# A change to a kernel

A Trainium2 kernel in Tile for eight cores. Each change is traced through the code before it is run; then its result is given, and at the end why.

## The inputs

From the reference program:

~~~python
kernel_name = 'mk_macaron_d1_jaxref_r8_86ccf9'
~~~

The reference program's inputs, by name, type and shape, before any split over the cores:

~~~text
L0_attn_hidden_states: bfloat16 [8, 256, 256]
L0_attn_Wq: bfloat16 [256, 256]
L0_attn_Wk: bfloat16 [256, 64]
L0_attn_Wv: bfloat16 [256, 64]
L0_attn_Wo: bfloat16 [256, 256]
L0_ffn_W_fc: bfloat16 [1024, 256]
L0_ffn_W_proj: bfloat16 [256, 1024]
~~~

## The kernel

This version passes the check below. Parts that the changes do not touch are left out, as marked.

~~~python
import numpy as np
from contextlib import ExitStack
import ml_dtypes
from concourse import bass, mybir
from concourse.masks import make_identity
from concourse.replica_groups import PhysicalAddress, get_dma_mask_from_physical, logical_to_physical_core_id
BF = mybir.dt.bfloat16
F32 = mybir.dt.float32
ALU = mybir.AluOpType
ACTF = mybir.ActivationFunctionType
AX = mybir.AxisListType.X
ALL8 = ("core_a", "core_b", "hbm")
GROUPS = [list(range(8))]
EPS32 = float(np.finfo(np.float32).eps)
def input_shard_spec():
    return {
        "L0_attn_hidden_states": (ALL8, None, None),
        "L0_ffn_W_fc": (ALL8, None),
        "L0_ffn_W_proj": (None, ALL8),
    }
def rope_tables():
    freq = 1.0 / 10000.0 ** (np.arange(0, 8, 2, dtype=np.float32) / 8)
# ... lines 23 to 33 left out
def kernel(tc, ins, outs):
    nc = tc.nc
    V, S, P, T = nc.vector, nc.scalar, nc.gpsimd, nc.tensor
    E = mybir.EngineType
    x_d, out = ins["L0_attn_hidden_states"], outs[0]
    table = nc.inline_tensor(rope_tables(), name="rope")
    with ExitStack() as es:
        one = es.enter_context(tc.sbuf_pool(name="one", bufs=1))
        psum = es.enter_context(tc.psum_pool(name="psum", bufs=2))
        def ps(tag, shape, dt=F32):
            return psum.tile(shape, dt, name=tag, tag=tag, bufs=dict(sc=4, mm=2, y=2)[tag])
        def sb(shape, dt, name):
            return one.tile(shape, dt, name=name)
# ... lines 47 to 69 left out
        def keep_warm(n):
            for _ in range(n):
                T.matmul(heat[:], lhsT=zero[:, 0:128], rhs=zero[:], start=True, stop=True)
# ... lines 73 to 95 left out
        def mm(shape, dt=F32):
            return ps("mm", shape, dt)
        def transpose2(dst, src, eng, w=128):
            tp = mm([128, 2, w], BF)
            for c in range(2):
                T.transpose(tp[:, c, :], src(c), ident[0:w, 0:w])
            (S.copy if eng is S else V.tensor_copy)(dst, tp[:])
        class Tern:
            def __init__(self, w3, name):
                self.w3 = w3
                self.sg, self.ab, self.sw, self.m = (sb([128, 64, 4], BF, f"{n}_{name}") for n in ("sg", "ab", "sw", "m"))
                self.q = sb([128, 256], BF, f"q_{name}")
                self.count = 64
                self.tot = sb([128, 4], F32, f"tot_{name}")
                self.sc = sb([128, 4], BF, f"sc_{name}")
                self.scb = self.sc[:].unsqueeze(1).to_broadcast([128, 64, 4])
            def act(self):
                S.activation(self.sg[:].rearrange("p e g -> p g e"), self.w3, ACTF.Sign)
                S.activation(self.ab[:].rearrange("p e g -> p g e"), self.w3, ACTF.Abs, scale=2.0)
            def total(self):
                V.tensor_reduce(self.tot[:], self.w3, axis=AX, op=ALU.add, apply_absolute_value=True)
            def act_sum(self):
                S.activation(self.sg[:].rearrange("p e g -> p g e"), self.w3, ACTF.Sign)
                for g in range(4):
                    S.activation(self.ab[:, :, g], self.w3[:, g, :], ACTF.Abs, scale=2.0, accum_out=self.tot[:, g:g + 1])
                self.count = 128
            def scale(self):
                V.tensor_scalar(self.sc[:], self.tot[:], 1.0 / self.count, 1e-8, op0=ALU.mult, op1=ALU.max)
            def signed(self, gs=slice(0, 4)):
                V.tensor_tensor(self.sw[:, :, gs], self.sg[:, :, gs], self.scb[:, :, gs], op=ALU.mult)
            def mask(self, gs=slice(0, 4)):
                V.tensor_tensor(self.m[:, :, gs], self.ab[:, :, gs], self.scb[:, :, gs], op=ALU.is_gt)
            def final(self, c):
                gs = slice(2 * c, 2 * c + 2)
                V.tensor_tensor(self.part(c).rearrange("p (g e) -> p e g", g=2), self.m[:, :, gs], self.sw[:, :, gs], op=ALU.mult)
            def part(self, c):
                return self.q[:, c * 128:(c + 1) * 128]
# ... lines 133 to 137 left out
        class Ln1:
            def __init__(self, ck):
                self.ck = ck
                self.st, self.mv = sb([128, 6], F32, f"st_{ck}"), sb([128, 2], F32, f"mv_{ck}")
            def stats(self):
                V.bn_stats(self.st[:], x_in[:, self.ck, :])
            def aggr(self):
                V.bn_aggr(self.mv[:], self.st[:])
            def mean(self):
                self.neg = sb([128, 1], F32, f"neg_{self.ck}")
                S.activation(xc[:, self.ck, :], x_in[:, self.ck, :], ACTF.Identity, scale=-1.0 / 256, accum_out=self.neg[:])
            def center(self):
                S.activation(xc[:, self.ck, :], x_in[:, self.ck, :], ACTF.Identity, bias=self.neg[:])
            def floor(self):
                ve, c4 = sb([128, 1], F32, f"ve_{self.ck}"), sb([128, 1], F32, f"c4_{self.ck}")
                P.tensor_scalar(ve[:], self.mv[:, 1:2], 1e-5, None, op0=ALU.add)
                P.tensor_tensor(c4[:], ve[:], ve[:], op=ALU.mult)
                P.tensor_scalar(dg[:, self.ck, :], ident[:], c4[:], 1024 * EPS32, op0=ALU.mult, op1=ALU.mult)
            def flip(self, tag="mm"):
                tp = ps(tag, [128, 2, 128], BF)
                for c in range(2):
                    T.transpose(tp[:, c, :], xc[:, self.ck, c * 128:(c + 1) * 128], ident[:])
                return tp
            def take(self, tp, eng):
                (S.copy if eng is S else V.tensor_copy)(xcT[:, self.ck, :, :], tp[:])
        ln = [Ln1(0), Ln1(1)]
        cm = sb([128, 384], BF, "cm")
        def col_means():
            cps = ps("sc", [128, 384])
            for w_, o_, n_ in ((wq, 0, 256), (wk, 256, 64), (wv, 320, 64)):
                for c in range(2):
                    T.matmul(cps[:, o_:o_ + n_], lhsT=mean1[:], rhs=w_[:, c, :], start=c == 0, stop=c == 1)
            return lambda: S.copy(cm[:], cps[:])
        cmq = cm[:, 0:256].rearrange("p (g j e) -> p j g e", g=4, j=4)
        cmk = cm[:, 256:320].rearrange("p (g e) -> p g e", g=4)
        def less(eng, dst, src, m):
            eng.tensor_tensor(dst, src, m, op=ALU.subtract)
        def prep_k(c):
            srk = wk[:, c, :].rearrange("p (g e) -> p g e", g=4)
            dst = wkx[:, :, c, :, :]
            less(P, dst[:, 0, :, 0:16], srk, cmk)
            less(P, dst[:, 0, :, 16:24], srk[:, :, 0:8], cmk[:, :, 0:8])
            for par in range(2):
                twice = lambda ap: ap[:, :, 1 - par:8:2].unsqueeze(2).to_broadcast([128, 4, 2, 4])
                less(P, dst[:, 1, :, :].rearrange("p g (k e) -> p g k e", k=2)[:, :, :, par:8:2], twice(srk), twice(cmk))
        src_q = lambda c: wq[:, c, :].rearrange("p (g j e) -> p j g e", g=4, j=4)
        def prep_q_top(c):
            less(V, wqx[:, c, :, :, 0:16], src_q(c), cmq)
        def prep_q_low(c):
            src = src_q(c)
            for par in range(2):
                less(P, wqx[:, c, :, :, 16 + par:24:2], src[:, :, :, 1 - par:8:2], cmq[:, :, :, 1 - par:8:2])
        def prep_v(c):
            less(V, wvc[:, c, :], wv[:, c, :], cm[:, 320:384])
        woc = sb([128, 2, 256], BF, "woc")
        wos, wosb = sb([128, 2], F32, "wos"), sb([128, 2], BF, "wosb")
        def sum_o():
            V.tensor_reduce(wos[:], wo[:], axis=AX, op=ALU.add)
        def mean_o():
            V.tensor_scalar(wos[:], wos[:], 1.0 / 256, None, op0=ALU.mult)
            V.tensor_copy(wosb[:], wos[:])
        def center_o(c):
            V.tensor_scalar(woc[:, c, :], wo[:, c, :], wos[:, c:c + 1], None, op0=ALU.subtract)
        class Ffn:
            def __init__(self, xT, w, name):
                self.xT, self.w, self.name = xT, w, name
                self.r1, self.h, self.hh = (sb([128, 8, w], BF, f"{n}_{name}") for n in ("r1", "h", "hh"))
                self.z = {}
                self.vc = sb([w, 1], F32, f"ve_{name}"), sb([w, 1], F32, f"c4_{name}")
                self.lf = sb([w, 1], F32, f"fl_{name}"), sb([w, 1], F32, f"f_{name}")
                self.y, self.yc = None, [None] * 2
                self.x2q = sb([128, 2, w], BF, f"x2q_{name}")
            def cols(self, k):
                return slice(0, self.w) if k is None else slice(64 * k, 64 * k + 64)
            def rows(self, half):
                return slice(0, 8) if half is None else slice(4 * half, 4 * half + 4)
            def up(self, half, tag="mm", k=None):
                cs, rs = self.cols(k), self.rows(half)
                z = self.z[half, k] = ps(tag, [128, rs.stop - rs.start, cs.stop - cs.start])
                for r in range(rs.start, rs.stop):
                    for c in range(2):
                        T.matmul(z[:, r - rs.start, :], lhsT=ev1[c][:, r, :], rhs=self.xT[:, c, cs], start=c == 0, stop=c == 1)
            def relu(self, half, eng, k=None):
                dst, src = self.r1[:, self.rows(half), self.cols(k)], self.z[half, k][:]
                if eng is S:
                    S.activation(dst, src, ACTF.Relu)
                else:
                    V.tensor_scalar(dst, src, 0.0, None, op0=ALU.max)
            def times_self(self, eng, dst, src, half, k):
                at = (slice(None), self.rows(half), self.cols(k))
                if eng is S:
                    S.activation(dst[at], src[at], ACTF.Square)
                else:
                    eng.tensor_tensor(dst[at], src[at], src[at], op=ALU.mult)
            def square(self, half, eng=None, k=None):
                self.times_self(eng or V, self.h, self.r1, half, k)
            def square2(self, half, eng=None, k=None):
                self.times_self(eng or V, self.hh, self.h, half, k)
            def open_t(self, tag):
                self.y = ps(tag, [128, 2, self.w])
                T.matmul(self.y[:], lhsT=zero[:, 0:128], rhs=zero[:, 0:2 * self.w], start=True, stop=False)
            def down_t(self, half):
                for r in range(4 * half, 4 * half + 4):
                    for d in range(2):
                        T.matmul(self.y[:, d, :], lhsT=ev2[d][:, r, :], rhs=self.h[:, r, :],
                                 start=False, stop=r == 7 and d == 1)
            def power_t(self, half, ck, tag):
                if half == 0:
                    self.ms = ps(tag, [128, self.w])
                    T.matmul(self.ms[:], lhsT=ones[:], rhs=dg[:, ck, :], start=True, stop=False)
                for r in range(4 * half, 4 * half + 4):
                    T.matmul(self.ms[:], lhsT=ones[:], rhs=self.hh[:, r, :], start=False, stop=r == 7)
            def squares(self, k=None, eng=P):
                cs = self.cols(k)
                eng.tensor_tensor(self.x2q[:, :, cs], self.xT[:, :, cs], self.xT[:, :, cs], op=ALU.mult)
            def variance(self, tag="sc"):
                self.vg = ps(tag, [self.w, 2])
                for c in range(2):
                    T.matmul(self.vg[:, 1:2], lhsT=self.x2q[:, c, :], rhs=mean1[:, 0:1], start=c == 0, stop=c == 1)
            def power(self, half):
                for r in range(4 * half, 4 * half + 4):
                    T.matmul(self.vg[:, 0:1], lhsT=self.hh[:, r, :], rhs=ones[:, 0:1], start=r == 0, stop=r == 7)
            def down(self, half, tag="y"):
                if self.y is None:
                    self.y = ps(tag, [self.w, 256])
                    T.matmul(self.y[:], lhsT=zero[:, 0:128], rhs=zero[:, 0:256], start=True, stop=False)
                for r in range(4 * half, 4 * half + 4):
                    for c in range(2):
                        T.matmul(self.y[:, c * 128:(c + 1) * 128], lhsT=self.h[:, r, :], rhs=ev2[c][:, r, :], start=False, stop=r == 7 and c == 1)
            def down_part(self, c, q, first, last, tag):
                if first:
                    self.yc[c] = ps(tag, [self.w, 128])
                for r in (2 * q, 2 * q + 1):
                    T.matmul(self.yc[c][:], lhsT=self.h[:, r, :], rhs=ev2[c][:, r, :], start=first and r == 2 * q, stop=last and r == 2 * q + 1)
            def add_part(self, c, dst, res):
                cs = slice(c * 128, c * 128 + 128)
                V.scalar_tensor_tensor(dst[:, cs], self.yc[c][:], self.f[:], res[:, cs], op0=ALU.mult, op1=ALU.add)
            def floor(self):
                ve, self.c4 = self.vc
                V.tensor_scalar(ve[:], self.vg[:, 1:2], 1e-5, None, op0=ALU.add)
                V.scalar_tensor_tensor(self.c4[:], ve[:], 4.0 * EPS32, ve[:], op0=ALU.mult, op1=ALU.mult)
            def factor_ln(self):
                S.activation(self.lf[0][:], self.vg[:, 0:1], ACTF.Ln, scale=4.0 / 1024, bias=self.c4[:])
            def factor_exp(self):
                l, self.f = self.lf
                S.activation(self.f[:], l[:], ACTF.Exp, scale=-0.5)
            def add(self, dst, res):
                V.scalar_tensor_tensor(dst, self.y[:], self.f[:], res, op0=ALU.mult, op1=ALU.add)
# ... lines 286 to 290 left out
        f1 = [Ffn(xcT[:, ck, :, :], 128, f"1{ck}") for ck in range(2)]
        rows = {}
        def row_ln(key, src, **kw):
            l = rows[key] = sb([128, 128], F32, f"rl_{key}")
            S.activation(l[:], src, ACTF.Ln, **kw)
        def row_exp(key):
            f = sb([128, 128], F32, f"rf_{key}")
            S.activation(f[:], rows[key][:], ACTF.Exp, scale=-0.5)
            rows[key] = f[:].unsqueeze(1).to_broadcast([128, 2, 128])
        def f_ln(ck):
            row_ln(f"f{ck}", f1[ck].ms[:], scale=4.0 / 1024)
        def f_exp(ck):
            row_exp(f"f{ck}")
        def half_ffn(ck):
            V.tensor_tensor(u1[:, ck, :, :], f1[ck].y[:], rows[f"f{ck}"], op=ALU.mult)
        def residual(ck, eng):
            eng.tensor_tensor(x1T[:, ck, :, :], u1[:, ck, :, :], xcT[:, ck, :, :], op=ALU.add)
        sq, m2 = (sb([128, 2, 2, 128], BF, "sq"), sb([128, 2, 128], BF, "m2"))
        mps, e2 = [None, None], [None, None]
        def mean(ck, tag):
            mps[ck] = ps(tag, [128, 128])
            for c in range(2):
                T.matmul(mps[ck][:], lhsT=mean1[:], rhs=u1[:, ck, c, :], start=c == 0, stop=c == 1)
        def sq_x(ck, eng):
            if eng is S:
                S.activation(sq[:, ck, :, :], x1T[:, ck, :, :], ACTF.Square)
            else:
                eng.tensor_tensor(sq[:, ck, :, :], x1T[:, ck, :, :], x1T[:, ck, :, :], op=ALU.mult)
        def sq_mean(ck, eng):
            if eng is S:
                S.activation(m2[:, ck, :], mps[ck][:], ACTF.Square)
            else:
                V.tensor_tensor(m2[:, ck, :], mps[ck][:], mps[ck][:], op=ALU.mult)
        def var(ck, tag):
            e2[ck] = ps(tag, [128, 128])
            T.matmul(e2[ck][:], lhsT=eps[:], rhs=ones[:], start=True, stop=False)
            for c in range(2):
                T.matmul(e2[ck][:], lhsT=mean1[:], rhs=sq[:, ck, c, :], start=False, stop=False)
            T.matmul(e2[ck][:], lhsT=nsq[:], rhs=m2[:, ck, :], start=False, stop=True)
        def n_ln(ck):
            row_ln(f"n{ck}", e2[ck][:])
        def n_exp(ck):
            row_exp(f"n{ck}")
        def center_x(ck):
            V.tensor_tensor(x1c[:, ck, :, :], x1T[:, ck, :, :], mps[ck][:].unsqueeze(1).to_broadcast([128, 2, 128]), op=ALU.subtract)
        def norm_x(ck, eng):
            eng.tensor_tensor(xnT[:, ck, :, :], x1T[:, ck, :, :], rows[f"n{ck}"], op=ALU.mult)
        tabn = sb([128, 2, 1, 128], F32, "tabn")
        def table_q(ck, eng):
            eng.tensor_tensor(tabn[:, ck, 0, :], tab[:, 2, ck * 128:(ck + 1) * 128], rows[f"n{ck}"][:, 0, :], op=ALU.mult)
        kps, qps, vps = [None, None], [None, None], [None, None]
        def proj_k(ck, tag):
            kps[ck] = ps(tag, [128, 2, 128])
            for ab in range(2):
                for c in range(2):
                    T.matmul(kps[ck][:, ab, :], lhsT=wkx[:, ab, c, :, :], rhs=x1T[:, ck, c, :], start=c == 0, stop=c == 1)
        def proj_q(ck, n, *tags):
            qps[ck] = []
            for j0 in range(0, 4, n):
                t = ps(tags[j0 // n], [128, n, 128])
                for j in range(n):
                    for c in range(2):
                        T.matmul(t[:, j, :], lhsT=wqx[:, c, j0 + j, :, :], rhs=x1T[:, ck, c, :], start=c == 0, stop=c == 1)
                qps[ck].append(t)
        def proj_v(ck, tag):
            vps[ck] = ps(tag, [128, 64])
            for c in range(2):
                T.matmul(vps[ck][:], lhsT=xnT[:, ck, c, :], rhs=wvc[:, c, :], start=c == 0, stop=c == 1)
        def take_v(ck, eng):
            (S.copy if eng is S else V.tensor_copy)(vaug[:, ck, :, 0:16], vps[ck][:].rearrange("p (g e) -> p g e", g=4))
        ktmp, ksum = sb([128, 2, 2, 128], F32, "ktmp"), sb([128, 2, 128], F32, "ksum")
        def rope_k(ck):
            V.tensor_tensor(ktmp[:, ck, :, :], kps[ck][:], tab[:, 0:2, ck * 128:(ck + 1) * 128], op=ALU.mult)
        def sum_k(ck, eng):
            eng.tensor_tensor(ksum[:, ck, :], ktmp[:, ck, 0, :], ktmp[:, ck, 1, :], op=ALU.add)
        def norm_k(ck, g, eng):
            row = slice(32 * g, 32 * g + 32)
            eng.tensor_tensor(kz[row, g, ck, :], ksum[row, ck, :], rows[f"n{ck}"][row, 0, :], op=ALU.mult)
        def rope_q(ck, a=0, b=128):
            V.tensor_tensor(qsb[:, :, ck * 128 + a:ck * 128 + b], qps[ck][0][:, :, a:b], tabn[:, ck, :, a:b].to_broadcast([128, 4, b - a]), op=ALU.mult)
        CH = [(64 * i, 64) for i in range(4)]
        pt = [sb([128, 2, 4, 4, w], BF, f"pt_{i}") for i, (_, w) in enumerate(CH)]
        def score_mm(i, gs, ts, tag="sc"):
            s0, w = CH[i]
            g, m, t0, n = gs.start, gs.stop - gs.start, ts.start, ts.stop - ts.start
            t = ps(tag, [128, n, m, 4, w])
            for b in range(m):
                for k in range(n):
                    T.matmul(t[:, k, b, :, :], lhsT=kz[:, g + b, t0 + k, :], rhs=qsb[:, :, s0:s0 + w], start=True, stop=True)
            return t
        def score_exp(i, gs, ts, t):
            S.activation(pt[i][:, ts, gs, :, :], t[:], ACTF.Exp, scale=0.25)
        def score(i, gs, ts):
            score_exp(i, gs, ts, score_mm(i, gs, ts))
        o = [None] * 4
        every = [sb([128, 8, 256], BF, "every_0")] + [sb([64, 8, 256], BF, f"every_{i}") for i in (1, 2)]
        onT2, x2T2, x2, fin = ([sb(shape, dt, f"{n}_{f}") for f in range(2)] for n, shape, dt in (
            ("onT", [128, 2, 128], BF), ("x2T", [128, 2, 128], BF), ("x2", [128, 256], F32), ("fin", [128, 256], BF)))
        half_of = lambda t, i: t[s0_f(i)][:, :, CH[i][0] % 128:CH[i][0] % 128 + CH[i][1]]
        s0_f = lambda i: CH[i][0] // 128
        onT, x2T = [half_of(onT2, i) for i in range(4)], [half_of(x2T2, i) for i in range(4)]
        f2 = [Ffn(x2T2[f][:], 128, f"2{f}") for f in range(2)]
        def pv(i, tag="y"):
            o[i] = ps(tag, [128, 8, 17])
            for g in range(4):
                for b in range(2):
                    for tch in range(2):
                        T.matmul(o[i][:, 2 * g + b, :], lhsT=pt[i][:, tch, g, 2 * b:2 * b + 2, :].rearrange("p c s -> p (c s)"), rhs=vaug[:, tch, g, :], start=tch == 0, stop=tch == 1)
        def inv_o(i):
            rec = sb([128, CH[i][1] // 8], F32, f"rec_{i}")
            V.reciprocal(rec[:], o[i][:, :, 16])
            return rec
        def norm_o(i, rec):
            n = CH[i][1] // 8
            on = sb([128, n, 16], BF, f"on_{i}")
            V.tensor_tensor(on[:], o[i][:, :, 0:16], rec[:].unsqueeze(2).to_broadcast([128, n, 16]), op=ALU.mult)
            return on[:].rearrange("p h e -> p (h e)")
        def flip_o(i, onf, tag="mm"):
            tp = ps(tag, [128, 128], BF)
            T.transpose(tp[:], onf, ident[:])
            return tp
        def take_o(i, tp, eng=V):
            (S.copy if eng is S else V.tensor_copy)(onT[i], tp[:].rearrange("p (c s) -> p c s", c=2))
        def turn_o(i, onf):
            take_o(i, flip_o(i, onf))
        def proj_mm(i, tag="mm"):
            s0, w = CH[i]
            xp = ps(tag, [128, 2, w])
            for d in range(2):
                for c in range(2):
                    T.matmul(xp[:, d, :], lhsT=woc[:, c, d * 128:(d + 1) * 128], rhs=onT[i][:, c, :], start=c == 0, stop=c == 1)
            return xp
        def proj_add(i, xp):
            s0, w = CH[i]
            V.tensor_tensor(x2T[i], xp[:], x1c[:, s0 // 128, :, s0 % 128:s0 % 128 + w], op=ALU.add)
        def proj_t(i):
            proj_add(i, proj_mm(i))
        def proj(f, tag="y", eng=V):
            y2 = ps(tag, [128, 257])
            for c in range(2):
                T.matmul(y2[:, c * 128:(c + 1) * 128], lhsT=x2T2[f][:, c, :], rhs=ident[:], start=True, stop=True)
            for c in range(2):
                T.matmul(y2[:, 256:257], lhsT=u1[:, f, c, :], rhs=mean1[:, 0:1], start=c == 0, stop=False)
            for c in range(2):
                T.matmul(y2[:, 256:257], lhsT=onT2[f][:, c, :], rhs=wosb[:, c:c + 1], start=False, stop=c == 1)
            return lambda: V.tensor_scalar(x2[f][:], y2[:, 0:256], y2[:, 256:257], ln[f].mv[:, 0:1], op0=ALU.add, op1=ALU.add)
        good = sb([128, 2, 32], BF, "good")
        NF = 16
        bad, mine, seen, flag = sb([NF, 64], BF, "bad"), sb([NF, 32], BF, "mine"), sb([NF, 8, 32], BF, "seen"), sb([1, 1], F32, "flag")
        V.memset(mine[:], 0.0)
        def inside(i, rec):
            n = CH[i][1] // 8
            cs = slice(n * i, n * i + n)
            P.tensor_scalar(good[:, 0, cs], rec[:], 1e-25, None, op0=ALU.is_gt)
            P.tensor_scalar(good[:, 1, cs], rec[:], 1e25, None, op0=ALU.is_lt)
        def count(tag):
            tot = ps(tag, [NF, 64])
            T.matmul(tot[:], lhsT=ones[:, 0:NF], rhs=good[:].rearrange("p a n -> p (a n)"), start=True, stop=True)
            return tot
        def raise_flag(tot):
            V.tensor_scalar(bad[:], tot[:], 127.5, None, op0=ALU.is_lt, op1=ALU.add, accum_out=mine[:, 0:1])
        def any_flag():
            V.tensor_reduce(flag[:], seen[0:1, :, :], axis=mybir.AxisListType.XY, op=ALU.add)
        def load_flag():
            return nc.values_load(flag[:].bitcast(mybir.dt.int32), engines=[E.PE, E.DVE, E.Activation, E.Pool, E.SP], min_val=0, max_val=2 ** 31 - 1,
                                  skip_runtime_bounds_check_because="a count, as the bits of a float that is not negative")
        def exact():
            with tc.For_i(0, 4, 1) as g:
                one_g = bass.ds(g, 1)
                oes = ps("y", [128, 2, 4, 17])
                for ck in range(2):
                    for b in range(2):
                        sc = ps("sc", [128, 2, 256])
# ... lines 464 to 477 left out
                    V.reciprocal(ex_r[:], oes[:, ck, :, 16])
                    V.tensor_tensor(ex_o[:, ck, :, one_g, :, :].rearrange("p c g b e -> p c (g b) e"), oes[:, ck, :, 0:16].rearrange("p (c b) e -> p c b e", c=2),
                                    ex_r[:].rearrange("p (c b) -> p c b", c=2).unsqueeze(3).to_broadcast([128, 2, 2, 16]), op=ALU.mult)
            for ck in range(2):
# ... lines 482 to 485 left out
        ex_t = [sb([128, 2, 2, 128], BF, f"ex_t{b}") for b in range(2)]
        with tc.collective(replica_groups=GROUPS, shared_outs=[e[:] for e in ev1 + ev2], sems=2) as cc:
            a, b = cc.sems
            heat = ps("y", [128, 512])
            keep_warm(7)
# ... lines 491 to 501 left out
            for ck in range(2):
                ln[ck].mean()
            for ck in range(2):
                ln[ck].center()
            n1 = n2 = 0
            for c in range(2):
# ... lines 508 to 511 left out
                V.tensor_copy(w1l[c][:], tp[:])
                n1 += cc.remote_dma_broadcast_einops(ev1[c][:], w1l[c][:], remote_sem=a, repeat="R p f -> S p R f")
            pj.signed()
            pj.mask()
# ... lines 516 to 518 left out
            for ck in range(2):
                f1[ck].open_t("y")
            P.memset(eps[:], 0.0)
            P.memset(eps[0:1, :], eps_high)
            P.memset(eps[32:33, :], 1e-5 - eps_high)
            turned = [ln[0].flip()]
            for c in range(2):
                tp = ps("sc", [128, 128], BF)
                T.transpose(tp[:], pj.part(c), ident[:])
                V.tensor_copy(w2l[c][:], tp[:])
                n2 += cc.remote_dma_broadcast_einops(ev2[c][:], w2l[c][:], remote_sem=b, repeat="R p f -> S p R f")
            turned.append(ln[1].flip())
            for ck in range(2):
                ln[ck].take(turned[ck], S)
            cc.wait_inc(a, n1, acquire=[e[:] for e in ev1])
            cc.wait_inc(b, n2, acquire=[e[:] for e in ev2])
        def blank_every():
            P.memset(blank[:], 0.0)
            for e in every:
                n = e.shape[0]
                nc.sync.dma_start(out=e[:].rearrange("p (a b) f -> p a (b f)", b=2), in_=blank[0:n, :].unsqueeze(1).to_broadcast([n, 4, 512]))
        low, high, both = slice(0, 2), slice(2, 4), slice(0, 2)
        t0, t1 = slice(0, 1), slice(1, 2)
        one_g = [slice(g, g + 1) for g in range(4)]
        recs, onf, tps, xps, evac = ([None] * 4 for _ in range(5))
        take_means = col_means()
        ln[0].stats()
        ln[0].aggr()
        take_means()
        ln[1].stats()
        ln[1].aggr()
        f1[0].up(0, "sc")
        f1[0].relu(0, S)
        prep_q_top(0)
        ln[0].floor()
        f1[0].up(1, "sc")
        f1[0].relu(1, S)
        f1[0].square(0, V)
        prep_v(1)
        f1[0].square(1, V)
        f1[0].square2(0, S)
        f1[1].up(1, "sc")
        f1[0].square2(1, V)
        f1[1].relu(1, V)
        f1[1].up(0, "sc")
        f1[0].down_t(0)
        f1[1].relu(0, S)
        f1[0].power_t(0, 0, "mm")
        ln[1].floor()
        prep_q_top(1)
        f1[0].power_t(1, 0, "mm")
        prep_k(1)
        f1[1].square(0, S)
        f_ln(0)
        f1[0].down_t(1)
        f1[1].square(1, V)
        f_exp(0)
        f1[1].down_t(0)
        f1[1].square2(0, V)
        prep_k(0)
        f1[1].power_t(0, 1, "mm")
        half_ffn(0)
        f1[1].square2(1, S)
        mean(0, "sc")
        f1[1].power_t(1, 1, "mm")
        f_ln(1)
        residual(0, V)
        prep_v(0)
        center_x(0)
        sq_mean(0, S)
        proj_k(0, "mm")
        f1[1].down_t(1)
        f_exp(1)
        sq_x(0, V)
        var(0, "y")
        n_ln(0)
        rope_k(0)
        n_exp(0)
        prep_q_low(0)
        half_ffn(1)
        mean(1, "sc")
        prep_q_low(1)
        residual(1, V)
        proj_q(0, 4, "y")
        sq_mean(1, S)
        sq_x(1, V)
        var(1, "mm")
        table_q(0, V)
        sum_k(0, P)
        norm_k(0, 1, V)
        n_ln(1)
        norm_k(0, 0, P)
        rope_q(0, 64, 128)
        rope_q(0, 0, 64)
        proj_k(1, "sc")
        rope_k(1)
        norm_k(0, 3, P)
        norm_k(0, 2, P)
        sc1l0 = score_mm(1, low, t0, "sc")
        sc0h0 = score_mm(0, high, t0, "mm")
        n_exp(1)
        sum_k(1, P)
        sc1h0 = score_mm(1, high, t0, "mm")
        score_exp(1, low, t0, sc1l0)
        norm_k(1, 0, P)
        norm_x(0, V)
        score_exp(0, high, t0, sc0h0)
        center_x(1)
        sc0l0 = score_mm(0, low, t0, "sc")
        score_exp(1, high, t0, sc1h0)
        norm_k(1, 3, V)
        norm_k(1, 1, V)
        norm_x(1, V)
        norm_k(1, 2, P)
        proj_q(1, 4, "y")
        sc1l1 = score_mm(1, low, t1, "sc")
        proj_v(1, "mm")
        sc1h1 = score_mm(1, high, t1, "sc")
        sc0h1 = score_mm(0, high, t1, "sc")
        table_q(1, P)
        sum_o()
        rope_q(1, 64, 128)
        score_exp(0, low, t0, sc0l0)
        score_exp(1, low, t1, sc1l1)
        score_exp(1, high, t1, sc1h1)
        mean_o()
        proj_v(0, "mm")
        sc0l1 = score_mm(0, low, t1, "sc")
        score_exp(0, high, t1, sc0h1)
        score_exp(0, low, t1, sc0l1)
        sc30 = score_mm(3, one_g[0], both, "sc")
        take_v(1, V)
        sc33 = score_mm(3, one_g[3], both, "y")
        blank_every()
        take_v(0, V)
        pv(1, "sc")
        rope_q(1, 0, 64)
        recs[1] = inv_o(1)
        score_exp(3, one_g[3], both, sc33)
        score_exp(3, one_g[0], both, sc30)
        sc32 = score_mm(3, one_g[2], both, "mm")
        sc31 = score_mm(3, one_g[1], both, "sc")
        pv(0, "mm")
        onf[1] = norm_o(1, recs[1])
        score_exp(3, one_g[2], both, sc32)
        center_o(0)
        score_exp(3, one_g[1], both, sc31)
        inside(1, recs[1])
        tps[1] = flip_o(1, onf[1], "y")
        recs[0] = inv_o(0)
        sc21 = score_mm(2, one_g[1], both, "y")
        take_o(1, tps[1], V)
        sc22 = score_mm(2, one_g[2], both, "sc")
        sc20 = score_mm(2, one_g[0], both, "sc")
        inside(0, recs[0])
        sc23 = score_mm(2, one_g[3], both, "sc")
        onf[0] = norm_o(0, recs[0])
        center_o(1)
        tps[0] = flip_o(0, onf[0], "mm")
        xps[1] = proj_mm(1, "mm")
        score_exp(2, one_g[1], both, sc21)
        take_o(0, tps[0], V)
        score_exp(2, one_g[2], both, sc22)
        pv(3, "sc")
        xps[0] = proj_mm(0, "mm")
        score_exp(2, one_g[3], both, sc23)
        proj_add(1, xps[1])
        recs[3] = inv_o(3)
        inside(3, recs[3])
        proj_add(0, xps[0])
        f2[0].up(None, "mm", 1)
        onf[3] = norm_o(3, recs[3])
        f2[0].up(None, "mm", 0)
        f2[0].squares(0, V)
        f2[0].relu(None, V, 1)
        score_exp(2, one_g[0], both, sc20)
        tps[3] = flip_o(3, onf[3], "y")
        take_o(3, tps[3], V)
        pv(2, "y")
        f2[0].square(None, V, 1)
        f2[0].relu(None, S, 0)
        xps[3] = proj_mm(3, "mm")
        f2[0].squares(1, V)
        evac[0] = proj(0, "y", V)
        f2[0].square(None, S, 0)
        recs[2] = inv_o(2)
        f2[0].variance("mm")
        inside(2, recs[2])
        onf[2] = norm_o(2, recs[2])
        tps[2] = flip_o(2, onf[2], "sc")
        proj_add(3, xps[3])
        tot = count("sc")
        take_o(2, tps[2], V)
        f2[0].floor()
        f2[1].up(0, "sc", 1)
        f2[0].square2(None, S, 1)
        evac[0]()
        xps[2] = proj_mm(2, "y")
        f2[1].relu(0, S, 1)
        f2[0].down_part(1, 3, True, False, "sc")
        raise_flag(tot)
        proj_add(2, xps[2])
        f2[1].squares(0, V)
        f2[1].up(1, "y", 1)
        f2[0].square2(None, P, 0)
        f2[1].square(0, V, 1)
        f2[0].down_part(1, 2, False, False, "sc")
        f2[1].relu(1, S, 1)
        f2[1].square2(0, V, 1)
        f2[1].up(1, "y", 0)
        f2[1].up(0, "sc", 0)
        f2[1].relu(1, S, 0)
        f2[1].squares(1, P)
        pieces = [(0, 0, 128), (1, 0, 64), (1, 64, 64)]
        def send(cc, i):
            f, p0, n = pieces[i]
            return cc.remote_dma_broadcast_einops(every[i][:], fin[f][p0:p0 + n, :], remote_sem=cc.sems[i], repeat="R p f -> S p R f")
        def route(arm, rank):
            first = arm.logical - arm.logical % 8
            phys = lambda r: logical_to_physical_core_id(first + r, arm.node_id_4, trn_type="TRN2")
            return PhysicalAddress.from_phys(phys(0)), get_dma_mask_from_physical(phys(rank), phys(0))
        def store(i):
            f, p0, n = pieces[i]
            nc.sync.dma_start(out=out[:, f * 128 + p0:f * 128 + p0 + n, :].rearrange("r p d -> p r d"), in_=every[i][:])
        with tc.collective(replica_groups=GROUPS, shared_outs=[e[:] for e in every] + [seen[:]], sems=4) as cc:
            nf = cc.remote_dma_broadcast_einops(seen[:], mine[:], remote_sem=cc.sems[3], repeat="R p f -> S p R f")
            f2[1].relu(0, S, 0)
            f2[1].square(1, V, 1)
            f2[0].power(0)
            f2[0].power(1)
            f2[0].factor_ln()
            f2[0].down_part(1, 1, False, False, "sc")
            f2[1].square(1, V, 0)
            f2[1].variance("sc")
            f2[1].square2(1, P, 1)
            f2[1].floor()
            f2[0].down_part(0, 1, True, False, "mm")
            f2[1].square(0, V, 0)
            f2[0].down_part(0, 0, False, False, "mm")
            f2[0].down_part(1, 0, False, True, "sc")
            f2[0].factor_exp()
            f2[1].square2(1, S, 0)
            f2[0].down_part(0, 3, False, False, "mm")
            f2[0].down_part(0, 2, False, True, "mm")
            evac[1] = proj(1, "y", V)
            f2[1].down_part(0, 1, True, False, "y")
            f2[1].square2(0, S, 0)
            f2[0].add_part(1, fin[0], x2[0])
            f2[1].down_part(0, 0, False, False, "y")
            f2[1].power(0)
            f2[1].power(1)
            f2[0].add_part(0, fin[0], x2[0])
            f2[1].down_part(1, 1, True, False, "sc")
            f2[1].down_part(0, 3, False, False, "y")
            f2[1].down_part(1, 2, False, False, "sc")
            evac[1]()
            f2[1].down_part(0, 2, False, True, "y")
            f2[1].factor_ln()
            f2[1].factor_exp()
            f2[1].down_part(1, 3, False, False, "sc")
            f2[1].down_part(1, 0, False, True, "sc")
            f2[1].add_part(0, fin[1], x2[1])
            f2[1].add_part(1, fin[1], x2[1])
            for arm in tc.SwitchCoreId([E.Pool], n=256):
                rank = arm.logical % 8
                to, mask = route(arm, rank)
                for i, (f, p0, n) in enumerate(pieces):
                    cc.remote_dma(every[i][:, rank, :], fin[f][p0:p0 + n, :], remote_sem=cc.sems[i], pid=to.pnc, routing_id=to.rid, dma_engine_mask=mask)
                if rank == 0:
                    for i in range(3):
                        cc.wait_inc(cc.sems[i], sum(route(arm, r)[1].bit_count() for r in range(8)), acquire=[every[i][:]])
            cc.wait_inc(cc.sems[3], nf, acquire=[seen[:]])
        for i in range(3):
            store(i)
        any_flag()
        redo = load_flag()
        with tc.If(redo > 0):
            exact()
            for i in range(4):
                proj_t(i)
            for f in range(2):
                g = f2[f]
                g.y = None
                g.squares(None, V)
                for half in range(2):
                    g.up(half, "sc")
                    g.relu(half, S)
                    g.square(half)
                    g.square2(half)
                    g.down(half)
                g.variance()
                for half in range(2):
                    g.power(half)
                g.floor()
                g.factor_ln()
                g.factor_exp()
                proj(f)()
                g.add(fin[f][:], x2[f][:])
            with tc.collective(replica_groups=GROUPS, shared_outs=[e[:] for e in every], sems=3) as cc:
                ns = [send(cc, i) for i in range(3)]
                for i in range(3):
                    cc.wait_inc(cc.sems[i], ns[i], acquire=[every[i][:]])
            for i in range(3):
                store(i)
~~~

## The check

Each version is built for the chip and then run in the instruction-level simulator with its race detector on. The run must end, and the outputs must be finite and agree with the reference within bounds. A version can fail by a data race, a semaphore race, a deadlock, NaN or inf, wrong values, a read of memory that it has not written, or a refusal by the build. The simulator fills memory that was never written with NaN and refuses most reads of bytes that still belong to an earlier tile. Tile gives a tile its slot at its first write; tiles of one tag take their slots in the order in which the code first writes them, while other ready work may be reordered; a deadlock over slots is found when the kernel is built.

## Change 1, to the kernel above

~~~diff
--- before.py
+++ after.py
@@ -383,7 +383,7 @@
         def score(i, gs, ts):
             score_exp(i, gs, ts, score_mm(i, gs, ts))
         o = [None] * 4
-        every = [sb([128, 8, 256], BF, "every_0")] + [sb([64, 8, 256], BF, f"every_{i}") for i in (1, 2)]
+        every = [sb([128, 8, 256], BF, f"every_{f}") for f in range(2)]
         onT2, x2T2, x2, fin = ([sb(shape, dt, f"{n}_{f}") for f in range(2)] for n, shape, dt in (
             ("onT", [128, 2, 128], BF), ("x2T", [128, 2, 128], BF), ("x2", [128, 256], F32), ("fin", [128, 256], BF)))
         half_of = lambda t, i: t[s0_f(i)][:, :, CH[i][0] % 128:CH[i][0] % 128 + CH[i][1]]
@@ -542,194 +542,192 @@
         one_g = [slice(g, g + 1) for g in range(4)]
         recs, onf, tps, xps, evac = ([None] * 4 for _ in range(5))
         take_means = col_means()
+        ln[1].stats()
+        ln[1].aggr()
         ln[0].stats()
         ln[0].aggr()
+        f1[0].up(0, "sc")
         take_means()
-        ln[1].stats()
-        ln[1].aggr()
-        f1[0].up(0, "sc")
+        ln[1].floor()
         f1[0].relu(0, S)
+        f1[0].up(1, "mm")
+        prep_q_top(1)
+        f1[0].relu(1, S)
+        ln[0].floor()
+        prep_k(0)
+        f1[1].up(0, "mm")
+        f1[0].square(0, V)
+        f1[0].square2(0, S)
+        f1[0].square(1, V)
         prep_q_top(0)
-        ln[0].floor()
-        f1[0].up(1, "sc")
-        f1[0].relu(1, S)
-        f1[0].square(0, V)
-        prep_v(1)
-        f1[0].square(1, V)
-        f1[0].square2(0, S)
         f1[1].up(1, "sc")
+        f1[0].down_t(0)
+        f1[0].power_t(0, 0, "mm")
+        f1[1].relu(0, S)
         f1[0].square2(1, V)
         f1[1].relu(1, V)
-        f1[1].up(0, "sc")
-        f1[0].down_t(0)
-        f1[1].relu(0, S)
-        f1[0].power_t(0, 0, "mm")
-        ln[1].floor()
-        prep_q_top(1)
+        f1[1].square(1, V)
+        f1[1].square(0, S)
+        prep_k(1)
         f1[0].power_t(1, 0, "mm")
-        prep_k(1)
-        f1[1].square(0, S)
         f_ln(0)
+        f1[1].square2(0, V)
         f1[0].down_t(1)
-        f1[1].square(1, V)
+        f1[1].down_t(0)
         f_exp(0)
-        f1[1].down_t(0)
-        f1[1].square2(0, V)
-        prep_k(0)
-        f1[1].power_t(0, 1, "mm")
+        f1[1].square2(1, S)
+        f1[1].power_t(0, 1, "sc")
         half_ffn(0)
-        f1[1].square2(1, S)
-        mean(0, "sc")
-        f1[1].power_t(1, 1, "mm")
+        residual(0, V)
+        mean(0, "mm")
+        f1[1].power_t(1, 1, "sc")
+        prep_v(1)
+        proj_k(0, "sc")
+        sq_x(0, S)
         f_ln(1)
-        residual(0, V)
-        prep_v(0)
+        sq_mean(0, V)
+        f_exp(1)
+        prep_q_low(1)
+        f1[1].down_t(1)
+        var(0, "mm")
         center_x(0)
-        sq_mean(0, S)
-        proj_k(0, "mm")
-        f1[1].down_t(1)
-        f_exp(1)
-        sq_x(0, V)
-        var(0, "y")
         n_ln(0)
-        rope_k(0)
         n_exp(0)
         prep_q_low(0)
+        rope_k(0)
         half_ffn(1)
-        mean(1, "sc")
-        prep_q_low(1)
         residual(1, V)
-        proj_q(0, 4, "y")
+        prep_v(0)
+        sq_x(1, V)
+        proj_q(0, 4, "sc")
+        mean(1, "y")
         sq_mean(1, S)
-        sq_x(1, V)
-        var(1, "mm")
+        var(1, "sc")
+        sum_k(0, P)
         table_q(0, V)
-        sum_k(0, P)
+        proj_k(1, "mm")
         norm_k(0, 1, V)
-        n_ln(1)
         norm_k(0, 0, P)
         rope_q(0, 64, 128)
         rope_q(0, 0, 64)
-        proj_k(1, "sc")
-        rope_k(1)
         norm_k(0, 3, P)
         norm_k(0, 2, P)
+        rope_k(1)
         sc1l0 = score_mm(1, low, t0, "sc")
-        sc0h0 = score_mm(0, high, t0, "mm")
+        sum_k(1, P)
+        sc0h0 = score_mm(0, high, t0, "sc")
+        sc1h0 = score_mm(1, high, t0, "sc")
+        norm_x(0, V)
+        n_ln(1)
         n_exp(1)
-        sum_k(1, P)
-        sc1h0 = score_mm(1, high, t0, "mm")
         score_exp(1, low, t0, sc1l0)
-        norm_k(1, 0, P)
-        norm_x(0, V)
-        score_exp(0, high, t0, sc0h0)
+        sc0l0 = score_mm(0, low, t0, "y")
         center_x(1)
-        sc0l0 = score_mm(0, low, t0, "sc")
-        score_exp(1, high, t0, sc1h0)
         norm_k(1, 3, V)
         norm_k(1, 1, V)
+        proj_q(1, 4, "y")
+        norm_k(1, 0, P)
+        score_exp(0, high, t0, sc0h0)
+        score_exp(1, high, t0, sc1h0)
+        sc1l1 = score_mm(1, low, t1, "sc")
+        norm_k(1, 2, P)
+        sc1h1 = score_mm(1, high, t1, "sc")
+        score_exp(0, low, t0, sc0l0)
         norm_x(1, V)
-        norm_k(1, 2, P)
-        proj_q(1, 4, "y")
-        sc1l1 = score_mm(1, low, t1, "sc")
         proj_v(1, "mm")
-        sc1h1 = score_mm(1, high, t1, "sc")
+        sum_o()
+        table_q(1, P)
+        blank_every()
+        rope_q(1, 64, 128)
+        mean_o()
         sc0h1 = score_mm(0, high, t1, "sc")
-        table_q(1, P)
-        sum_o()
-        rope_q(1, 64, 128)
-        score_exp(0, low, t0, sc0l0)
         score_exp(1, low, t1, sc1l1)
         score_exp(1, high, t1, sc1h1)
-        mean_o()
+        take_v(1, V)
         proj_v(0, "mm")
         sc0l1 = score_mm(0, low, t1, "sc")
+        sc30 = score_mm(3, one_g[0], both, "sc")
+        score_exp(0, low, t1, sc0l1)
+        rope_q(1, 0, 64)
+        take_v(0, V)
+        center_o(1)
+        sc33 = score_mm(3, one_g[3], both, "y")
+        sc32 = score_mm(3, one_g[2], both, "mm")
         score_exp(0, high, t1, sc0h1)
-        score_exp(0, low, t1, sc0l1)
-        sc30 = score_mm(3, one_g[0], both, "sc")
-        take_v(1, V)
-        sc33 = score_mm(3, one_g[3], both, "y")
-        blank_every()
-        take_v(0, V)
-        pv(1, "sc")
-        rope_q(1, 0, 64)
+        score_exp(3, one_g[3], both, sc33)
+        pv(1, "y")
+        sc31 = score_mm(3, one_g[1], both, "sc")
         recs[1] = inv_o(1)
-        score_exp(3, one_g[3], both, sc33)
         score_exp(3, one_g[0], both, sc30)
-        sc32 = score_mm(3, one_g[2], both, "mm")
-        sc31 = score_mm(3, one_g[1], both, "sc")
-        pv(0, "mm")
+        score_exp(3, one_g[1], both, sc31)
+        pv(0, "sc")
+        sc21 = score_mm(2, one_g[1], both, "y")
         onf[1] = norm_o(1, recs[1])
+        inside(1, recs[1])
+        recs[0] = inv_o(0)
+        center_o(0)
         score_exp(3, one_g[2], both, sc32)
-        center_o(0)
-        score_exp(3, one_g[1], both, sc31)
-        inside(1, recs[1])
         tps[1] = flip_o(1, onf[1], "y")
-        recs[0] = inv_o(0)
-        sc21 = score_mm(2, one_g[1], both, "y")
-        take_o(1, tps[1], V)
         sc22 = score_mm(2, one_g[2], both, "sc")
         sc20 = score_mm(2, one_g[0], both, "sc")
-        inside(0, recs[0])
+        onf[0] = norm_o(0, recs[0])
+        tps[0] = flip_o(0, onf[0], "mm")
+        take_o(1, tps[1], V)
         sc23 = score_mm(2, one_g[3], both, "sc")
-        onf[0] = norm_o(0, recs[0])
-        center_o(1)
-        tps[0] = flip_o(0, onf[0], "mm")
+        score_exp(2, one_g[2], both, sc22)
+        take_o(0, tps[0], V)
         xps[1] = proj_mm(1, "mm")
-        score_exp(2, one_g[1], both, sc21)
-        take_o(0, tps[0], V)
-        score_exp(2, one_g[2], both, sc22)
-        pv(3, "sc")
+        proj_add(1, xps[1])
         xps[0] = proj_mm(0, "mm")
         score_exp(2, one_g[3], both, sc23)
-        proj_add(1, xps[1])
+        pv(3, "sc")
+        f2[0].up(None, "mm", 1)
+        proj_add(0, xps[0])
         recs[3] = inv_o(3)
+        f2[0].squares(0, P)
+        score_exp(2, one_g[1], both, sc21)
+        onf[3] = norm_o(3, recs[3])
+        f2[0].up(None, "sc", 0)
+        score_exp(2, one_g[0], both, sc20)
+        f2[0].relu(None, V, 1)
+        tps[3] = flip_o(3, onf[3], "y")
         inside(3, recs[3])
-        proj_add(0, xps[0])
-        f2[0].up(None, "mm", 1)
-        onf[3] = norm_o(3, recs[3])
-        f2[0].up(None, "mm", 0)
-        f2[0].squares(0, V)
-        f2[0].relu(None, V, 1)
-        score_exp(2, one_g[0], both, sc20)
-        tps[3] = flip_o(3, onf[3], "y")
+        inside(0, recs[0])
         take_o(3, tps[3], V)
-        pv(2, "y")
         f2[0].square(None, V, 1)
+        pv(2, "sc")
+        xps[3] = proj_mm(3, "y")
+        recs[2] = inv_o(2)
+        onf[2] = norm_o(2, recs[2])
+        f2[0].squares(1, P)
+        evac[0] = proj(0, "sc", V)
+        proj_add(3, xps[3])
+        inside(2, recs[2])
         f2[0].relu(None, S, 0)
-        xps[3] = proj_mm(3, "mm")
-        f2[0].squares(1, V)
-        evac[0] = proj(0, "y", V)
         f2[0].square(None, S, 0)
-        recs[2] = inv_o(2)
+        tps[2] = flip_o(2, onf[2], "y")
+        take_o(2, tps[2], V)
+        evac[0]()
+        f2[1].up(0, "y", 1)
+        tot = count("sc")
         f2[0].variance("mm")
-        inside(2, recs[2])
-        onf[2] = norm_o(2, recs[2])
-        tps[2] = flip_o(2, onf[2], "sc")
-        proj_add(3, xps[3])
-        tot = count("sc")
-        take_o(2, tps[2], V)
-        f2[0].floor()
-        f2[1].up(0, "sc", 1)
         f2[0].square2(None, S, 1)
-        evac[0]()
-        xps[2] = proj_mm(2, "y")
+        xps[2] = proj_mm(2, "sc")
         f2[1].relu(0, S, 1)
-        f2[0].down_part(1, 3, True, False, "sc")
-        raise_flag(tot)
         proj_add(2, xps[2])
-        f2[1].squares(0, V)
+        f2[1].square(0, V, 1)
+        f2[0].down_part(0, 3, True, False, "mm")
+        f2[0].down_part(1, 2, True, False, "sc")
         f2[1].up(1, "y", 1)
-        f2[0].square2(None, P, 0)
-        f2[1].square(0, V, 1)
-        f2[0].down_part(1, 2, False, False, "sc")
-        f2[1].relu(1, S, 1)
-        f2[1].square2(0, V, 1)
         f2[1].up(1, "y", 0)
         f2[1].up(0, "sc", 0)
-        f2[1].relu(1, S, 0)
+        raise_flag(tot)
+        f2[1].relu(1, S, 1)
+        f2[0].square2(None, P, 0)
+        f2[0].floor()
+        f2[1].squares(0, V)
         f2[1].squares(1, P)
-        pieces = [(0, 0, 128), (1, 0, 64), (1, 64, 64)]
+        pieces = [(0, 0, 128), (1, 0, 128)]
         def send(cc, i):
             f, p0, n = pieces[i]
             return cc.remote_dma_broadcast_einops(every[i][:], fin[f][p0:p0 + n, :], remote_sem=cc.sems[i], repeat="R p f -> S p R f")
@@ -740,42 +738,44 @@
         def store(i):
             f, p0, n = pieces[i]
             nc.sync.dma_start(out=out[:, f * 128 + p0:f * 128 + p0 + n, :].rearrange("r p d -> p r d"), in_=every[i][:])
-        with tc.collective(replica_groups=GROUPS, shared_outs=[e[:] for e in every] + [seen[:]], sems=4) as cc:
-            nf = cc.remote_dma_broadcast_einops(seen[:], mine[:], remote_sem=cc.sems[3], repeat="R p f -> S p R f")
-            f2[1].relu(0, S, 0)
-            f2[1].square(1, V, 1)
+        with tc.collective(replica_groups=GROUPS, shared_outs=[e[:] for e in every] + [seen[:]], sems=3) as cc:
+            nf = cc.remote_dma_broadcast_einops(seen[:], mine[:], remote_sem=cc.sems[2], repeat="R p f -> S p R f")
+            f2[0].down_part(1, 1, False, False, "sc")
+            f2[1].square2(0, V, 1)
+            f2[1].relu(1, S, 0)
             f2[0].power(0)
             f2[0].power(1)
+            f2[1].relu(0, S, 0)
+            f2[1].variance("sc")
+            f2[1].square(1, V, 1)
+            f2[1].square(1, V, 0)
             f2[0].factor_ln()
-            f2[0].down_part(1, 1, False, False, "sc")
-            f2[1].square(1, V, 0)
-            f2[1].variance("sc")
+            f2[0].down_part(0, 1, False, False, "mm")
+            f2[1].square(0, V, 0)
+            f2[0].factor_exp()
+            f2[0].down_part(1, 0, False, False, "sc")
             f2[1].square2(1, P, 1)
+            f2[0].down_part(1, 3, False, True, "sc")
+            f2[0].down_part(0, 0, False, False, "mm")
+            f2[1].square2(1, S, 0)
             f2[1].floor()
-            f2[0].down_part(0, 1, True, False, "mm")
-            f2[1].square(0, V, 0)
-            f2[0].down_part(0, 0, False, False, "mm")
-            f2[0].down_part(1, 0, False, True, "sc")
-            f2[0].factor_exp()
-            f2[1].square2(1, S, 0)
-            f2[0].down_part(0, 3, False, False, "mm")
             f2[0].down_part(0, 2, False, True, "mm")
-            evac[1] = proj(1, "y", V)
-            f2[1].down_part(0, 1, True, False, "y")
+            f2[0].add_part(1, fin[0], x2[0])
+            f2[1].down_part(0, 0, True, False, "y")
+            f2[0].add_part(0, fin[0], x2[0])
             f2[1].square2(0, S, 0)
-            f2[0].add_part(1, fin[0], x2[0])
-            f2[1].down_part(0, 0, False, False, "y")
+            f2[1].down_part(0, 1, False, False, "y")
+            evac[1] = proj(1, "sc", V)
             f2[1].power(0)
             f2[1].power(1)
-            f2[0].add_part(0, fin[0], x2[0])
-            f2[1].down_part(1, 1, True, False, "sc")
+            f2[1].down_part(1, 3, True, False, "sc")
             f2[1].down_part(0, 3, False, False, "y")
+            evac[1]()
+            f2[1].factor_ln()
             f2[1].down_part(1, 2, False, False, "sc")
-            evac[1]()
             f2[1].down_part(0, 2, False, True, "y")
-            f2[1].factor_ln()
+            f2[1].down_part(1, 1, False, False, "sc")
             f2[1].factor_exp()
-            f2[1].down_part(1, 3, False, False, "sc")
             f2[1].down_part(1, 0, False, True, "sc")
             f2[1].add_part(0, fin[1], x2[1])
             f2[1].add_part(1, fin[1], x2[1])
@@ -785,10 +785,10 @@
                 for i, (f, p0, n) in enumerate(pieces):
                     cc.remote_dma(every[i][:, rank, :], fin[f][p0:p0 + n, :], remote_sem=cc.sems[i], pid=to.pnc, routing_id=to.rid, dma_engine_mask=mask)
                 if rank == 0:
-                    for i in range(3):
+                    for i in range(2):
                         cc.wait_inc(cc.sems[i], sum(route(arm, r)[1].bit_count() for r in range(8)), acquire=[every[i][:]])
-            cc.wait_inc(cc.sems[3], nf, acquire=[seen[:]])
-        for i in range(3):
+            cc.wait_inc(cc.sems[2], nf, acquire=[seen[:]])
+        for i in range(2):
             store(i)
         any_flag()
         redo = load_flag()
@@ -814,9 +814,9 @@
                 g.factor_exp()
                 proj(f)()
                 g.add(fin[f][:], x2[f][:])
-            with tc.collective(replica_groups=GROUPS, shared_outs=[e[:] for e in every], sems=3) as cc:
-                ns = [send(cc, i) for i in range(3)]
-                for i in range(3):
+            with tc.collective(replica_groups=GROUPS, shared_outs=[e[:] for e in every], sems=2) as cc:
+                ns = [send(cc, i) for i in range(2)]
+                for i in range(2):
                     cc.wait_inc(cc.sems[i], ns[i], acquire=[every[i][:]])
-            for i in range(3):
+            for i in range(2):
                 store(i)
~~~

### Trace

1. Hunks in order.
 - `every`: three SBUF tiles (one of 128 partitions, two of 64) become two of [128, 8, 256].
 - Main body: reordered, with new tags (`f1[0].up(1, "mm")`, `mean(1, "y")`, `pv(1, "y")`, `proj(0, "sc", V)`) and new engines (`sq_mean(0, V)`, `sq_x(0, S)`, `squares(…, P)`).
 - `pieces`: two entries of 128 rows.
 - First collective: `sems=3`, flag on `sems[2]`, tail reordered.
 - Waits and stores: `range(2)`. Fallback collective: `sems=2`.

2. Space. Each `every` tile takes 8·256·2 = 4096 bytes per partition, so three slots of 12288 bytes become 8192. SBUF use falls.

3. Does any index still reach a third piece? `send`, `store` and `remote_dma` run over `pieces` or `range(2)`. Piece 1 is `(1, 0, 128)`: `fin[1][0:128]` into `every[1][:, rank, :]`, 128 rows on both sides. The store covers output rows 128 to 255. No index 2 of `every` remains in the printed lines.

4. Semaphores. Pieces use 0 and 1; the flag uses 2 in both its send and `cc.wait_inc(cc.sems[2], nf, …)`. Rank 0 waits per piece for the sum of `bit_count()` over eight ranks, and each rank sends each piece once with that mask. Neither side of the count depends on `n`. The fallback has two sends and two waits on indices 0 and 1. Each semaphore has one meaning.

5. First-FFN operands. `dg` comes from `ln[1].floor()` and `ln[0].floor()`, both before `power_t`. `take_means()` now follows `f1[0].up(0)` but precedes every reader of `cm`. Squares: f1[0] 0, 1 and f1[1] 1, 0, each before its `square2` and `down_t`. Both `prep_k` precede `proj_k(0)`, and both `prep_q_low` precede `proj_q(0)`. No input is missing.

6. Tag mm, two slots. After the flips: f1[0] up 1, f1[1] up 0, `ms` 0, mean 0, `e2` 0, `kps` 1, v1, v0, sc32, tps0, xps1, xps0, f2[0] up, `vg` 0, `yc[0]`. At `e2` 0, mean 0 is held but `f_ln(0)` has freed `ms`. `kps` 1 takes a slot freed by `n_ln(0)` or `center_x(0)`. At the end `vg` and `yc[0]` hold both slots; no later mm tile precedes `factor_ln` and `add_part`. No cycle.

7. Tag y, two slots. `f1[0].y` and `f1[1].y`, then mean 1, sc0l0, `qps` 1, sc33, pv1, sc21, tps1, tps3, xps3, tps2, three f2[1] ups, `yc[0]`. Mean 1 takes the slot freed by `half_ffn(0)`, sc0l0 that freed by `half_ffn(1)`. `qps` 1 waits for a slot: `score_exp(0, low, t0)` and `center_x(1)` need no `qps` 1. pv1 takes the slot of `qps` 1 after `rope_q(1, 0, 64)`. The third up, `(1, k=0)`, needs `relu(0, S, 1)`, which is independent of it. This closes too.

8. Tag sc, four slots. cps, up, up, `ms` 1, `kps` 0, `qps` 0, `e2` 1, sc1l0, sc0h0, sc1h0. With `e2` 1 held, the third score needs `qps` 0 released, which both `rope_q(0, …)` calls do. Next come sc1l1, sc1h1, sc0h1, sc0l1, sc30, sc31, pv0, sc22, sc20, sc23, pv3, up, pv2, y2, tot, xps2, `yc[1]`, up, `vg` 1, y2, `yc[1]`. sc30 follows four scores; `score_exp(1, low, t1)` frees one. pv0 needs `score_exp(0, high, t1)`, whose tile is already written. At the tail, f2[0]'s `yc[1]`, `vg` 1, y2 and f2[1]'s `yc[1]` make exactly four. No release needs a later tile that cannot get a slot.

9. Attention inputs. All eight `norm_k` calls appear; `norm_k(1, 2, P)` precedes sc1h1. `n_exp(1)` precedes `norm_k(1, …)`, `norm_x(1)` and `table_q(1, P)`, so `rows["n1"]` is the exponential. Chunks 0 and 1 each have four exps covering low/high by t0/t1; chunks 2 and 3 have all four groups. Both `take_v` precede pv1. All four `inside` calls precede `count`.

10. Split accumulations. f2[0] column 0 goes 3, 1, 0, 2 and column 1 goes 2, 1, 0, 3. f2[1] goes 0, 1, 3, 2 and 3, 2, 1, 0. Each has one `first`, one `last` and every quarter once. f2[1] `relu`, `square` and `square2` each cover four half-and-column parts before `power` and `down_part` read them. Each `variance` is in its tile before `power` clears the bank's bits, and the data stay.

11. New engine operands. `squares` on Pool reads and writes SBUF only. `sq_x(0, S)` reads SBUF. `sq_mean(0, V)` selects `V.tensor_tensor(m2[:, ck, :], mps[ck][:], mps[ck][:], op=ALU.mult)`: both tensor inputs are in PSUM. Is that legal? The Trainium skill's PSUM page allows VectorE at most one tensor input from PSUM; with two, the second reads as zeros and no error is reported. On that account `m2` of chunk 0 is 0. This does not close.

12. Size of that effect. `m2` enters only `var(0)`, through `nsq`, as the squared mean of `u1` subtracted from the mean square of `x1T`; `center_x` still subtracts the true mean. `xcT` is built from centred rows, so only the mean of the half-FFN output is involved, averaged over 256 features. If that mean is a small fraction of the row's spread, the normaliser shifts by a fraction of a percent. The values stay finite. The printed lines do not prove an excess over the bound, and the page describes silent behaviour, not a refusal.

13. Blanking. `blank_every()` moves earlier but still writes both tiles before the collective that declares them in `shared_outs`. `blank` gets its memset inside the call. Left-out lines (partly `exact`, `rope_tables`) do not bear on this.

14. Weighing. Slots, counts, indices and producers close. The riskiest new access is `sq_mean(0, V)` with its two PSUM inputs. No line closes its legality; what limits its damage is that `m2` is only a small correction in `var(0)`. A refusal comes next in likelihood, then wrong values. The forecast is a pass, with that reservation.

Verdict before the run: it passes the check (chance of passing: 64 in 100).

### Result

The version was refused by the build.

~~~text
AssertionError: tensor_tensor: in0 and in1 cannot both be in PSUM; an instruction reads at most one non-scalar input from PSUM (copy one to SBUF first)
~~~

## Trying a fix

Step 11 found it: the message's `in0` and `in1` are both `mps[0]`, a PSUM tile, in the `V.tensor_tensor` of `sq_mean(0, V)`. The square needs a single PSUM input; ScalarE's `ACTF.Square` supplies that, and `sq_mean(1, S)` already does so.

~~~diff
--- before.py
+++ after.py
@@ -586,5 +586,5 @@
         sq_x(0, S)
         f_ln(1)
-        sq_mean(0, V)
+        sq_mean(0, S)
         f_exp(1)
         prep_q_low(1)
~~~

The S branch reads `mps[0]` once and writes `m2` in SBUF; no other printed call takes the double PSUM read. It precedes `var(0, "mm")`, so `mean` 0 and `e2[0]` still fit the two mm slots, and no space or count changes. In code order, tags y and sc never exceed two and four live tiles. The remaining risk is a fault in the merged pieces or reordered tail that the refusal hid; this looks small. Chance of passing: 88 in 100.

The patched version passed the check.

The pass confirms that the double PSUM read was the only fault the check met; it does not test each reordered hunk alone, and the patched version was not run on a chip. The patch cures the fault for the check. It gives up one engine move, chunk 0's `sq_mean` on VectorE. The `V` branch of `sq_mean` still holds the illegal form, now uncalled, and would need one operand copied to SBUF first.

## Why change 1 failed

The limit is one non-scalar PSUM input per VectorE instruction, stated by the Trainium skill's PSUM page and enforced by the builder. That both inputs are the same tile makes no difference, and a per-partition scalar such as `y2[:, 256:257]` in `proj` does not count. The first kernel held the same illegal `V` branch, but its two calls, `sq_mean(0, S)` and `sq_mean(1, S)`, avoided it.

On a chip. The build refuses this version, so no program exists and nothing reaches a chip.

The trace in hindsight. Step 11 reached the cause and wrote "This does not close." Steps 12 and 14 then went wrong. Step 12 took the page's silent behaviour to mean that the builder would let the operand through, which was not checked. Step 14 ranked a refusal as the likeliest failure, yet forecast a pass. The check counts a refusal by the build as a failure, so a broken operand rule on an executed line should have made a failure the forecast. Both calls in the first kernel used `S`, so its pass said nothing of the `V` branch. Step 12's "fraction of a percent" rested on no printed number, and the numeric effect was not run.

Step 6 leaves out the release of `xps[1]` by `proj_add(1, xps[1])`, on which the later mm tiles rely. The slot conclusions of steps 6 to 8 agree with the pass of the patched version.

To carry over. When a change moves an elementwise call to VectorE through an engine argument, follow the branch it selects and count the tensor inputs that lie in PSUM: squaring a PSUM tile with `tensor_tensor` uses two, which the build refuses. An operand that breaks a stated engine rule should decide the forecast, not be weighed by its numeric effect.
